# A change to a kernel

A Trainium2 kernel in raw Bass. Each change is traced through the code before it is run; then its result is given, and at the end why.

## The inputs

The reference program's inputs, by name, type and shape:

~~~text
x: float32 [50000, 160]
src: int32 [25000]
dst: int32 [25000]
edge_attr_10: float32 [25000, 10]
edge_attr_16: float32 [25000, 16]
edge_attr_4: float32 [25000, 4]
edge_attr_8: float32 [25000, 8]
node_vec1: float32 [50000, 1]
node_vec1_n2: float32 [50000, 1]
node_vec1_n3: float32 [50000, 1]
L0_gnn_W_sc_s: float32 [64, 64]
L0_gnn_W_sc_v: float32 [32, 32]
L0_gnn_W1_s: float32 [64, 64]
L0_gnn_W1_v: float32 [32, 32]
L0_gnn_W2_s: float32 [96, 64]
L0_gnn_W2_v: float32 [96, 32]
L0_gnn_W3: float32 [96, 1]
L0_gnn_fcW1: float32 [8, 64]
L0_gnn_fcW2: float32 [64, 192]
L1_gnn_W_si0: float32 [64, 64]
L1_gnn_W_si1: float32 [32, 32]
L1_gnn_W_l1_0: float32 [64, 64]
L1_gnn_W_l1_1: float32 [32, 32]
L1_gnn_W_l2_00: float32 [64, 64]
L1_gnn_W_l2_10: float32 [32, 64]
L1_gnn_W_l2_01: float32 [64, 32]
L1_gnn_W_l2_11: float32 [32, 32]
L1_gnn_W_fc1: float32 [10, 100]
L1_gnn_W_fc2: float32 [100, 192]
L2_gnn_Wfc1: float32 [16, 64]
L2_gnn_Wfc2: float32 [64, 192]
L2_gnn_Wsc0: float32 [64, 64]
L2_gnn_Wsc1: float32 [32, 32]
L2_gnn_Wl1_0: float32 [64, 64]
L2_gnn_Wl1_1: float32 [32, 32]
L2_gnn_Wl2_s: float32 [96, 64]
L2_gnn_Wl2_v: float32 [96, 32]
L2_gnn_Wa: float32 [96, 1]
L3_gnn_Ws_sc_a: float32 [64, 64]
L3_gnn_Wv_sc_a: float32 [32, 32]
L3_gnn_Ws_sc_c: float32 [64, 64]
L3_gnn_Wv_sc_c: float32 [32, 32]
L3_gnn_Ws_l1_a: float32 [64, 64]
L3_gnn_Wv_l1_a: float32 [32, 32]
L3_gnn_Ws_l1_c: float32 [64, 64]
L3_gnn_Wv_l1_c: float32 [32, 32]
L3_gnn_W_fc1: float32 [10, 100]
L3_gnn_W_fc2: float32 [100, 192]
L3_gnn_Ws_l2_a: float32 [96, 96]
L3_gnn_Wv_l2_a: float32 [96, 96]
L3_gnn_Ws_l2_c: float32 [96, 96]
L3_gnn_Wv_l2_c: float32 [96, 96]
L3_gnn_Ws_l3: float32 [96, 64]
L3_gnn_Wv_l3: float32 [96, 32]
~~~

## The kernel

This version passes the check below. Parts that the changes do not touch are left out, as marked.

~~~python
import numpy as np
import concourse.bass as bass
from concourse import mybir
from contextlib import ExitStack
N_NODES, N_EDGES = 50000, 25000
S, V = 64, 32
F = S + 3 * V
XW = F + 4
CH = 128
P = 128
BT = 4
NBLK = 100
NP = NBLK * BT * P
NPAIR = 98
NT = 2 * NPAIR
EP = NT * P
EA = 38
RING = 8
TRING = 4
SQRT_LAG = [2, 2, 2, 3]
APPLY_LAG = [4, 3, 3, 4]
STORE_LAG = [5, 4, 4, 5]
A_LEAD = [5, 2, 2, 2]
QUAD = 4
NRING = 8
X_EARLY = 4
OUT_LAG = 7
# ... lines 28 to 34 stand in the diff
W2C = T1 + 4 * V
W2C3 = 2 * (S + V + 4 * V)
# ... lines 37 to 40 left out
FAR = 262144.0
# ... lines 42 to 44 left out
SORT_COLS = 784
# ... lines 46 to 63 left out
    dict(fc1='L0_gnn_fcW1', fc2='L0_gnn_fcW2', s=['L0_gnn_W1_s'], v=['L0_gnn_W1_v'], cs=['L0_gnn_W_sc_s'],
         cv=['L0_gnn_W_sc_v'], l2s=['L0_gnn_W2_s'], l2v=['L0_gnn_W2_v'], ex='L0_gnn_W3'),
    dict(fc1='L1_gnn_W_fc1', fc2='L1_gnn_W_fc2', s=['L1_gnn_W_l1_0'], v=['L1_gnn_W_l1_1'], cs=['L1_gnn_W_si0'],
         cv=['L1_gnn_W_si1'], l2s=['L1_gnn_W_l2_00', 'L1_gnn_W_l2_10'], l2v=['L1_gnn_W_l2_01', 'L1_gnn_W_l2_11'],
         ex=None),
    dict(fc1='L2_gnn_Wfc1', fc2='L2_gnn_Wfc2', s=['L2_gnn_Wl1_0'], v=['L2_gnn_Wl1_1'], cs=['L2_gnn_Wsc0'],
         cv=['L2_gnn_Wsc1'], l2s=['L2_gnn_Wl2_s'], l2v=['L2_gnn_Wl2_v'], ex='L2_gnn_Wa'),
    dict(fc1='L3_gnn_W_fc1', fc2='L3_gnn_W_fc2', s=['L3_gnn_Ws_l1_a', 'L3_gnn_Ws_l1_c'],
         v=['L3_gnn_Wv_l1_a', 'L3_gnn_Wv_l1_c'], cs=['L3_gnn_Ws_sc_a', 'L3_gnn_Ws_sc_c'],
         cv=['L3_gnn_Wv_sc_a', 'L3_gnn_Wv_sc_c'], l2s=None, l2v=None, ex=None),
]
PACKED = [L["hid"] == 64 for L in LAYERS]
FC1C = [P if PACKED[l] else 2 * P for l in range(4)]
FC2C = [384 if PACKED[l] else 192 for l in range(4)]
WAT, WCOLS = [], 0
for l, L in enumerate(LAYERS):
    at = {}
    for key, width in (('fc1', FC1C[l]), ('fc2', FC2C[l]), ('w1', W1C * L["groups"])):
        at[key] = WCOLS
# ... lines 83 to 88 left out
def laid_out(w):
# ... lines 90 to 92 left out
    for l, L in enumerate(LAYERS):
        n, at, G = NAMES[l], WAT[l], L["groups"]
# ... lines 95 to 101 left out
        for key, tiles, of_s, of_v, width in (('w1', 2, 's', 'v', W1C), ('sc', BT, 'cs', 'cv', SCC)):
            for g in range(G):
                o = at[key] + width * g
                for t in range(tiles):
                    for piece in range(F // V):
                        row = t * F + V * piece
                        col = o + t * F + (S if row >= 4 * CH else 0)
                        if piece < 2:
                            block, of = slice(0, S), w[n[of_s][g]][V * piece:V * piece + V]
                        else:
                            block, of = slice(V * piece, V * piece + V), w[n[of_v][g]]
# ... lines 113 to 128 left out
def back(k, turn, lag, ring=RING):
    return (k - lag) % ring, turn + (k - lag) // ring
def steps(eng, first, last, steady, body, ring=RING):
# ... lines 132 to 139 left out
def within(q, lo, hi):
    return lo <= q < hi if isinstance(q, int) else True
def wait(eng, sem, value):
    if isinstance(value, int) and value <= 0:
        return
    eng.wait_ge(sem, value)
# ... lines 146 to 152 stand in the diff
        def sb(name, shape, dt=f32):
            return ctx.enter_context(nc.sbuf_tensor(name, shape, dt))
        def sem(name):
            return ctx.enter_context(nc.semaphore(name))
        def sems(name, n):
            return [sem(f"{name}{i}") for i in range(n)]
        xtab = [nodes] + [nc.dram_tensor(f"x_after_{l}", (NP, F), f32, kind="Internal").ap() for l in range(3)]
        agg = nc.dram_tensor("aggregates", (NP, AW), f32, kind="Internal").ap()
# ... lines 161 to 171 stand in the diff
        dst_marks = sb("dst_marks", [P, NPAIR, 2, 4])
        dst_count = sb("dst_count", [P, NPAIR, 2])
        ident = sb("ident", [P, P])
        ones = sb("ones", [P, 1])
        eps = sb("eps", [P, 1])
        half_pi = sb("half_pi", [P, 1])
        weights = sb("weights", [P, WCOLS])
# ... lines 179 to 181 left out
        fc1, fc2, w1 = ([weights[:, WAT[l][key]:WAT[l][key] + n(l)] for l in range(4)] for key, n in (
# ... lines 183 to 185 left out
        meta = sb("meta", [P, RING, MW])
        xg = sb("xg", [P, XGR, XC])
        nT = sb("nT", [P, 2, 5 * P])
        xT = nT[:, :, 0:3 * P]
# ... lines 190 to 202 stand in the diff
        an = arena[:, 0:n1].rearrange("p (r t c) -> p r t c", r=NRING, t=BT)
# ... lines 204 to 210 stand in the diff
        std = sb("std", [P, NRING, BT])
        newton = sb("newton", [P, 2, BT])
        rstd = sb("rstd", [P, NRING, BT])
# ... lines 214 to 218 left out
        def part(a, n, rows=NPAIR):
            return arena[0:rows, a:a + n]
# ... lines 221 to 231 left out
        dst1 = part(3028, 256)
        src1 = part(3284, 256)
        prv1 = part(3540, 256)
# ... lines 235 to 258 stand in the diff
        passed = {e: passed_any for e in ("sp", "gp", "pe", "dve", "act")}
        filled = sem("filled")
# ... lines 261 to 269 left out
        rows_in, attr_in0, weights_in, gates_in = sem("rows_in"), sem("attr_in0"), sem("weights_in"), sem("gates_in")
        ident_ready = sem("ident_ready")
# ... lines 272 to 282 stand in the diff
        marks_in, index_ready, count_chain, dst_ready = sems("marks_in", XGR), sem("index_ready"), sem("count_chain"), sem("dst_ready")
        extra_gated, tot_summed = sem("extra_gated"), sem("tot_summed")
        meta_in, ea_in = sems("meta_in", RING), sems("ea_in", XGR)
        gathered, spread = sems("gathered", RING), sems("spread", RING)
        turned, turned_out = sem("turned"), sem("turned_out")
# ... lines 288 to 296 stand in the diff
        nturned, nturned_out, sc_ready = sem("nturned"), sem("nturned_out"), sem("sc_ready")
        abs_ready, first_added, attr_copied = sem("abs_ready"), sem("first_added"), sem("attr_copied")
# ... lines 299 to 311 left out
        def edge_count(l, q):
            return q + (l * NPAIR + 1)
# ... lines 314 to 330 left out
        def _(sp):
# ... lines 332 to 336 left out
            sp.dma_start(pairs1, pair_rows(rec_pairs)).then_inc(rows_in, 16)
# ... lines 338 to 351 stand in the diff
                    if within(q, 0, NPAIR):
                        pair = q if isinstance(q, int) else sp.snap(q)
                        ea = rec_attr.rearrange("(q t p) c -> p q t c", t=2, p=P)
                        if l or within(q, RING, NPAIR):
                            wait(sp, spread[k], slot_count(l, k, turn - 1) * 32)
# ... lines 357 to 359 left out
                        wait(sp, turned, edge_count(l, q - XGR))
                        alone(sp, passed["sp"])
                        sp.dma_start(xg[:, k % XGR, EA_AT:XC].rearrange("p (t c) -> p t c", t=2)[:, :, 0:L["rad"]],
# ... lines 363 to 369 stand in the diff
                else:
                    sp.wait_ge(sc_ready, 2 * NBLK * l)
                sp.dma_start(sc[l], self_rows[:, WAT[l]['sc']:WAT[l]['sc'] + SCC * L["groups"]]).then_inc(sc_in, 16)
# ... lines 373 to 380 left out
                def row_load(b, k):
                    at = b if isinstance(b, int) else sp.snap(b)
                    sp.dma_start(xn[:, place(k)], xrows[bass.ds(at, 1)].rearrange("o p c -> (o p) c")).then_inc(x_in[k], 16)
# ... lines 384 to 388 left out
                for k in range(X_EARLY):
# ... lines 390 to 398 stand in the diff
                        wait(sp, x_added, b + ({0: 1, 3: NBLK + 1}[l] - NRING) if not isinstance(b, int) or b >= NRING else 0)
                    elif not isinstance(b, int) or b >= NRING:
                        wait(sp, sc_ready, 2 * (b + (l * NBLK + 1 - NRING)))
                    alone(sp, passed["sp"])
                    sp.dma_start(an[:, k].rearrange("p t c -> p (t c)"),
                                 arows[bass.ds(at, 1)].rearrange("o p c -> (o p) c")).then_inc(a_in[k], 16)
                def node_loads(b, k, turn):
# ... lines 406 to 408 left out
                    if l == 3 and within(b, OUT_LAG, NBLK + OUT_LAG):
                        kk, tt = back(k, turn, OUT_LAG, NRING)
# ... lines 411 to 415 left out
                        sp.dma_start(out_rows[bass.ds(done, 1)].rearrange("o p c -> (o p) c"), xn[:, place(kk)]).then_inc(stored[kk], 16)
# ... lines 417 to 428 left out
        def _(gp):
            gp.memset(ident[:, :], 0.0).then_inc(ident_ready, 1)
# ... lines 431 to 439 left out
            with gp.If(unsorted > 0):
                gp.iota(sort_a.bitcast(i32), pattern=[[1, SORT_COLS]], base=0, channel_multiplier=0).then_inc(iota_ready, 1)
                gp.iota(sort_s[:, 0:1].bitcast(i32), pattern=[[0, 1]], base=0, channel_multiplier=1).then_inc(iota_ready, 1)
# ... lines 443 to 449 stand in the diff
                    gp.dma_start(sort_pair, pairs[bass.ds(t * P, P), :]).then_inc(sort_io, 16)
                    gp.dma_start(sort_attr, eattr[bass.ds(t * P, P), :]).then_inc(sort_io, 16)
# ... lines 452 to 460 left out
            gp.engine_nop().then_inc(records_ready, 1)
            gp.wait_ge(meta_ready, 1)
            for l in range(4):
                def edge_moves(q, k, turn):
                    if within(q, 0, NPAIR):
                        gp.wait_ge(meta_in[k], slot_count(l, k, turn) * 16)
                        wait(gp, turned, edge_count(l, q - XGR))
                        if l == 0:
                            wait(gp, y_ready, edge_count(l, q - XGR))
# ... lines 470 to 476 left out
                    if within(q, 6, NPAIR + 6):
                        kk, tt = back(k, turn, 6)
# ... lines 479 to 562 left out
                def gate_and_add(b, k, turn):
# ... lines 564 to 579 left out
                    row = an[:, k, :, 2:AW]
# ... lines 581 to 588 left out
                def add_both(b, k, turn):
                    kk, tt = back(k, turn, 1, NRING)
# ... lines 591 to 596 left out
                    if within(b, 1, NBLK + 1):
# ... lines 598 to 604 left out
                        gp.tensor_tensor(x[:, 2:4], x[:, 2:4], second[:, kk % XGR, 2:4], ALU.add).then_inc(second_added, 1)
# ... lines 606 to 616 left out
        def _(pe):
            pe.wait_ge(ident_ready, 2)
            pe.wait_ge(viol_ready, 1)
            nc.tensor.matmul(bank[0][0:1, 0:1], viol, ones[0:NPAIR, 0:1], start=True, stop=True).then_inc(viol_summed, 1)
            for t in range(2):
                last = nc.tensor.transpose(bank[1][:, t * NPAIR:(t + 1) * NPAIR], dst0[:, t * P:(t + 1) * P],
                                           ident[0:NPAIR, 0:NPAIR])
            last.then_inc(cols_turned, 1)
            pe.wait_ge(fields_ready, 1)
# ... lines 626 to 639 stand in the diff
                last = nc.tensor.transpose(bank[6][0:96, 96 * j:96 * j + 96], raw[0:96, o + 96 * j:o + 96 * j + 96],
                                           ident[0:96, 0:96])
            last.then_inc(l2_done, 1)
            pe.wait_ge(l2_copied, 1)
            for g in range(2):
# ... lines 645 to 647 left out
                for c, row, first, end in V_BLOCKS:
                    v = strip + P + MF + first - row
# ... lines 650 to 655 stand in the diff
                L = LAYERS[l]
# ... lines 657 to 659 left out
                def edge_products(q, k, turn):
                    k2 = k % 2
                    given, made = within(q, 0, NPAIR), within(q, 1, NPAIR + 1)
                    sent, mapped = within(q, 3, NPAIR + 3), within(q, 4, NPAIR + 4)
                    if given:
                        pe.wait_ge(gathered[k], slot_count(l, k, turn) * 32)
                        pe.wait_ge(ea_in[k % XGR], given_count(l, k, turn) * 16)
                        wait(pe, turned_out, edge_count(l, q - 1))
                        for c in range(3):
# ... lines 669 to 692 stand in the diff
                            rows_of = lambda a, e: w2[l][:, a:e]
                            first = T1
                        else:
                            if t == 0:
                                wait(pe, tot_out[1], edge_count(l, q - 5))
                            else:
                                pe.wait_ge(tot_out[0], edge_count(l, q - 4))
                            part_of = lambda a, e: by_group(tb[t][:, 0:AW3])[:, :, a:e]
# ... lines 701 to 709 stand in the diff
                    if made:
                        k1 = (k - 1) % 2
                        pe.wait_ge(h_act, edge_count(l, q - 1))
                        wait(pe, wy_ready, edge_count(l, q - 2))
# ... lines 714 to 721 left out
                        if G == 1:
                            wait(pe, f_free, edge_count(l, q - 2))
# ... lines 724 to 727 left out
                        else:
                            wait(pe, f_summed, q - 1)
# ... lines 730 to 748 left out
                def node_products(b, k, turn):
                    kk, tt = back(k, turn, 1, NRING)
                    has_new, has_old = within(b, 0, NBLK), within(b, 1, NBLK + 1)
                    if has_new:
                        to = two_banks[k % 2]
# ... lines 754 to 812 left out
        def _(act):
# ... lines 814 to 820 left out
            for run in range(Z_FIRST):
                wait(act, zeroed[run % Z_OPEN], 16 * (run // Z_OPEN))
                clear(run)
            act.wait_ge(meta_ready, 1)
            act.wait_ge(weights_ready, 1)
            for l in range(4):
# ... lines 827 to 829 left out
                def edge_copies(q, k, turn):
                    k2 = k % 2
# ... lines 832 to 835 left out
                    if within(q, 0, NPAIR):
# ... lines 837 to 848 stand in the diff
                        if t == 0 and (l or within(q, 8, NPAIR + 8)):
                            wait(act, spread[k], slot_count(l, k, turn - 1) * 32)
                        if l < 2:
                            last = nc.scalar.activation(tot[:, kk % TRING, t, 0:AW], tb[t][:, 0:AW], ACT.Copy)
                        elif l == 2:
                            nc.scalar.activation(of_extra[:, t:t + 1], tb[t][:, 0:1], ACT.Copy,
                                                 scale=meta[:, kk, 18 + 3 * t:19 + 3 * t]).then_inc(extra_gated, 1)
# ... lines 856 to 883 left out
                def sines(b, k):
                    four = slice(k, k + QUAD)
# ... lines 886 to 893 left out
                def node_copies(b, k, turn):
                    if l < 3 and within(b, STORE_LAG[l], NBLK + STORE_LAG[l]):
                        kk, tt = back(k, turn, STORE_LAG[l], NRING)
# ... lines 897 to 910 left out
                    if l == 3 and within(b, 1, NBLK + 1):
                        kk, tt = back(k, turn, 1, NRING)
# ... lines 913 to 922 left out
                    if l and within(b, SQRT_LAG[l], NBLK + SQRT_LAG[l]):
                        kk, tt = back(k, turn, SQRT_LAG[l], NRING)
                        act.wait_ge(mv_ready, node_count(l, b - SQRT_LAG[l]))
                        nc.scalar.activation(std[:, kk, :], mv[:, kk, :, 1], ACT.Sqrt, bias=eps[:, :]).then_inc(std_ready, 1)
                    if within(b, APPLY_LAG[l], NBLK + APPLY_LAG[l]):
                        kk, tt = back(k, turn, APPLY_LAG[l], NRING)
                        act.wait_ge(shift_ready, node_count(l, b - APPLY_LAG[l]))
                        for t in range(BT):
                            row = xn[:, place(kk), t * F:(t + 1) * F]
# ... lines 932 to 936 left out
        def _(dve):
            count = [0]
            def link(ins):
                count[0] += 1
                ins.then_inc(chain, 1)
                dve.wait_ge(chain, count[0])
            link(nc.vector.memset(prev0, -1))
            dve.engine_nop().then_inc(filled, 1)
            nc.vector.memset(blank, 0.0).then_inc(blank_ready, 1)
# ... lines 946 to 952 stand in the diff
            nc.vector.tensor_copy(dst0, pairs0.rearrange("q (e c) -> q e c", c=2)[:, :, 1])
            nc.vector.tensor_copy(prv0[:, 0:1], prev0[:, 1:2])
            link(nc.vector.tensor_copy(prv0[:, 1:256], pairs0.rearrange("q (e c) -> q e c", c=2)[:, 0:255, 1]))
            link(nc.vector.tensor_tensor(less0, dst0, prv0, ALU.is_lt))
            nc.vector.tensor_reduce(viol, less0, AX.X, ALU.max).then_inc(viol_ready, 1)
# ... lines 958 to 964 left out
            with dve.If(unsorted > 0):
                dve.wait_ge(iota_ready, 2)
                edge, rank, lesser, equal, start = (sort_s[:, c:c + 1] for c in (1, 2, 3, 4, 5))
                nc.vector.tensor_copy(sort_iota, sort_a.bitcast(i32)).then_inc(sort_chain, 1)
                nc.vector.tensor_copy(edge, sort_s[:, 0:1].bitcast(i32)).then_inc(sort_chain, 1)
# ... lines 970 to 974 left out
                with dve.Fori(0, NT) as t:
                    n = [0]
                    def then(ins, at):
                        ins.then_inc(sort_chain, 1)
                        dve.wait_ge(sort_chain, at)
                        alone(dve, passed["dve"])
                    b0 = t * per + 2
                    then(nc.vector.tensor_copy(sort_s[:, 6:7], dall[:, bass.ds(t, 1)]), b0 + 1)
                    then(nc.vector.memset(rank, 0.0), b0 + 2)
# ... lines 984 to 990 stand in the diff
                        then(nc.vector.scalar_tensor_tensor(out=sort_a, in0=sort_iota, scalar=start, in1=sort_b,
                                                            op0=ALU.is_lt, op1=ALU.mult), b1 + 4)
                        then(nc.vector.tensor_reduce(equal, sort_a, AX.X, ALU.add), b1 + 5)
# ... lines 994 to 997 left out
                    nc.vector.tensor_copy(sort_s[:, 8:9].bitcast(i32), rank).then_inc(pos_ready, 1)
# ... lines 999 to 1003 left out
            dve.engine_nop().then_inc(rows_blank, 1)
            dve.wait_ge(rows_in, 48)
            two = lambda ap: ap.rearrange("q (e c) -> q e c", c=2)
            nc.vector.tensor_copy(dst1, two(pairs1)[:, :, 1])
            nc.vector.tensor_copy(src1, two(pairs1)[:, :, 0])
# ... lines 1009 to 1042 stand in the diff
            in_place = lambda ap, c: scaled(ap, ap, c)
            for l, L in enumerate(LAYERS):
# ... lines 1045 to 1057 left out
            strips = l2_rows[0:MF, :].rearrange("p (g c) -> p g c", g=2)
            for j, at in ((0, 0), (1, P + MF)):
# ... lines 1060 to 1069 stand in the diff
                def scale_self():
                    dve.wait_ge(sc_in, 16 * (l + 1))
                    for g in range(G):
                        for t in range(BT):
# ... lines 1074 to 1076 left out
                            last = in_place(sc[l][:, s_end:s_end + 3 * V], L["scv"])
                    last.then_inc(sc_scaled, 1)
                def edge_vectors(q, k, turn):
# ... lines 1080 to 1122 stand in the diff
                    if G == 1:
                        dve.wait_ge(gathered[k], slot_count(l, k, turn) * 32)
                        wait(dve, msg_ready, edge_count(l, q - 1))
                        if l == 0:
                            pair = q if isinstance(q, int) else dve.snap(q)
                            nc.vector.tensor_copy(meta[:, k, 14:16], xg[:, k % XGR, 0:2])
                            nc.vector.tensor_copy(meta[:, k, 16:18], xg[:, k % XGR, 2 * XW - 4:2 * XW - 2]).then_inc(src_attr, 1)
# ... lines 1130 to 1136 left out
                    else:
                        y = sh
                        wait(dve, msg_ready, edge_count(l, q - 1))
# ... lines 1140 to 1159 left out
                    nc.vector.tensor_tensor(dprod[:, :, :, :], wy[:, k2, :, 1:4, S:96], fv, ALU.mult).then_inc(dprod_ready, 1)
# ... lines 1161 to 1164 left out
                    if G == 1:
                        last.then_inc(f_free, 1)
# ... lines 1167 to 1175 stand in the diff
                    base = b * 2 + 2 * l * NBLK
                    kk, tt = back(k, turn, 1, NRING)
                    ka = (k - 2) % NRING if k % 2 == 0 else 0
                    stt = nc.vector.scalar_tensor_tensor
# ... lines 1180 to 1184 left out
                    for n in range(3):
                        ops += [lambda: stt(out=a, in0=y, scalar=-0.5, in1=v, op0=ALU.mult, op1=ALU.mult),
                                lambda: nc.vector.tensor_tensor(c, a, y, ALU.mult),
                                lambda to=y if n < 2 else found: stt(out=to, in0=c, scalar=1.5, in1=y, op0=ALU.add, op1=ALU.mult)]
# ... lines 1189 to 1294 left out
                if l == 1:
                    dve.wait_ge(marks_kept, NPAIR)
                    done = [0]
                    def then(ins):
# ... lines 1299 to 1312 stand in the diff
                    then(nc.vector.reciprocal(dst_count[:, :, :], dst_count[:, :, :]))
                    then(nc.vector.tensor_tensor(dst_count[:, :, :], dst_count[:, :, :], dst_count[:, :, :], ALU.mult))
# ... lines 1315 to 1317 left out
                    dve.engine_nop().then_inc(dst_ready, 1)
def kernel(**inputs):
# ... lines 1320 to 1327 left out
    wide = np.concatenate([marks, np.zeros((N_NODES, 1), np.float32)], axis=1)
# ... lines 1329 to 1349 left out
~~~

## The check

Each version is built for the chip and then run in the instruction-level simulator with its race detector on. The run must end, and the outputs must be finite and agree with the reference within bounds. A version can fail by a data race, a semaphore race, a deadlock, NaN or inf, wrong values, a read of memory that it has not written, or a refusal by the build. The simulator fills memory that was never written with NaN and refuses most reads of bytes that still belong to an earlier tile.

## Change 1, to the kernel above

~~~diff
--- before.py
+++ after.py
@@ -28,7 +28,7 @@
 XGR = 4
 AW = 2 + F
 AW3 = 2 * F
-MW = 26
+MW = 24
 MF = 96
 MC = 4 * MF
 T1 = 2 + S + V
@@ -146,7 +146,7 @@
 def alone(eng, passed):
     eng.sem_inc(passed, 1)
 def build(nc, nodes, front, back_rows, gate_rows, pairs, first4, eattr, main, small, self_rows, mark_rows, out):
-    f32, i32 = mybir.dt.float32, mybir.dt.int32
+    f32, i32, bf16 = mybir.dt.float32, mybir.dt.int32, mybir.dt.bfloat16
     ALU, ACT, AX = mybir.AluOpType, mybir.ActivationFunctionType, mybir.AxisListType
     ctx = ExitStack()
     with ctx:
@@ -161,11 +161,11 @@
         rec_pairs = nc.dram_tensor("sorted_pairs", (EP, 2), i32, kind="Internal").ap()
         rec_attr = nc.dram_tensor("sorted_attr", (EP, EA), f32, kind="Internal").ap()
         rec_first4 = nc.dram_tensor("sorted_first4", (EP, 4), f32, kind="Internal").ap()
-        dst_row = nc.dram_tensor("sorted_dst", (1, EP), f32, kind="Internal").ap()
+        flag_row = nc.dram_tensor("run_flags", (1, EP), bf16, kind="Internal").ap()
         dst_row0 = nc.dram_tensor("given_dst", (1, EP), f32, kind="Internal").ap()
-        same_all = sb("same_all", [P, EP])
+        wide = sb("wide", [P, EP])
+        flags_all = wide[:, 0:EP // 2].bitcast(bf16)
         meta_all = sb("meta_all", [P, NPAIR, MW])
-        dst_col = sb("dst_col", [P, NPAIR, 2])
         dst_index = sb("dst_index", [P, NPAIR, 2], i32)
         index_ring = sb("index_ring", [P, XGR, 2], i32)
         mark_ring = sb("mark_ring", [P, XGR, 2, 4])
@@ -190,13 +190,12 @@
         yv = sb("yv", [P, 2, 2, 4])
         msg = sb("msg", [P, 2, 2, 4, MF])
         dprod = sb("dprod", [P, 2, 3, 32])
-        carry = sb("carry", [P, 4, 3])
         arena = sb("arena", [P, NRING * BT * (F + AW)])
-        o1, o2, o3, o4 = 512, 512 + 4 * 384, 512 + 4 * 384 + 4 * F, 512 + 4 * 384 + 4 * F + 4 * MC
+        o1, o2, o3, o4 = 512, 512 + 4 * 384, 512 + 4 * 384 + 4 * F, 512 + 4 * 384 + 4 * F + 2 * 3 * 2 * P
         hT = arena[:, 0:o1].rearrange("p (b c) -> p b c", b=2)
         wy = arena[:, o1:o2].rearrange("p (b t h c) -> p b t h c", b=2, t=2, h=4)
         fsum = arena[:, o2:o3].rearrange("p (b t c) -> p b t c", b=2, t=2)
-        aggT = arena[:, o3:o4].rearrange("p (b t h e) -> p b t h e", b=2, t=2, h=3)
+        aggT = arena[:, o3:o4].rearrange("p (b h e) -> p b h e", b=2, h=3)
         tot = arena[:, o4:o4 + TRING * 2 * (2 + AW3)].rearrange("p (r t c) -> p r t c", r=TRING, t=2)
         n1 = NRING * BT * AW
         n2 = n1 + NRING * BT * F
@@ -204,7 +203,7 @@
         xn = arena[:, n1:n2].rearrange("p (r c) -> p r c", r=NRING)
         place = lambda k: (k + NRING - X_EARLY) % NRING
         assert o4 + TRING * 2 * (2 + AW3) <= n1 + place(0) * BT * F
-        second = same_all[:, 0:XGR * BT * F].rearrange("p (r t c) -> p r t c", r=XGR, t=BT)
+        second = wide[:, EP // 2:EP // 2 + XGR * BT * F].rearrange("p (r t c) -> p r t c", r=XGR, t=BT)
         attr = sb("attr", [P, NRING, BT, 3])
         stats = sb("stats", [P, 2, BT, 6])
         mv = sb("mv", [P, NRING, BT, 2])
@@ -235,24 +234,23 @@
         nxt1 = part(3796, 1)
         same1 = part(3800, 256)
         idx1 = part(4056, 256)
-        goes_on = part(4312, 2)
-        comes_in = part(4314, 2)
-        one_run = part(4316, 2)
-        later1 = part(4320, 256)
+        flag1 = part(4312, P).bitcast(bf16)
+        later1 = part(7020, 256)
+        run1 = part(6200, 256)
+        count1 = part(6456, 256)
+        count_in = part(6712, 1)
         sort_iota = arena[:, 4580:4580 + SORT_COLS]
         sort_a = arena[:, 5364:5364 + SORT_COLS]
         sort_b = arena[:, 6148:6148 + SORT_COLS]
         sort_s = arena[:, 6932:6948]
         sort_pair = arena[:, 6948:6950].bitcast(i32)
         sort_attr = arena[:, 6952:6952 + EA]
-        attr_rows = same_all[0:NPAIR, 4096:4096 + 256 * 4]
+        attr_rows = wide[0:NPAIR, EP // 2:EP // 2 + 256 * 4]
         blank = arena[:, 7424:7424 + ZN]
         raw = nT[:, :, :].rearrange("p b c -> p (b c)")[:, 0:SMALL]
-        flags1 = part(6200, 4 * P).rearrange("q (f e) -> q f e", f=4)
+        count_last, count_whole, count_past = (part(6720 + NPAIR * n, NPAIR, 1) for n in range(3))
         L2_STRIP = P + 3 * MF
         l2_rows = arena[:, 5364:5364 + 2 * L2_STRIP]
-        count_last, count_run, count_in, count_on = (weights[0:1, n * NT:(n + 1) * NT] for n in range(4))
-        assert 4 * NT <= WAT[1]['fc1']
         two_banks = [ctx.enter_context(nc.psum_tensor(f"bank{i}", [P, 1024], f32)) for i in range(4)]
         bank = [two_banks[i // 2][:, (i % 2) * 512:(i % 2) * 512 + 512] for i in range(8)]
         passed_any = sem("passed")
@@ -272,11 +270,11 @@
         chain = sem("chain")
         fields_ready, cols_turned = sem("fields_ready"), sem("cols_turned")
         l2_done, l2_copied = sem("l2_done"), sem("l2_copied")
-        dst_out, dst_in, weights_ready, same_ready = sem("dst_out"), sem("dst_in"), sem("weights_ready"), sem("same_ready")
-        dst_in_first = sem("dst_in_first")
+        flags_out, flags_in, weights_ready = sem("flags_out"), sem("flags_in"), sem("weights_ready")
+        flags_in_first = sem("flags_in_first")
         meta_ready = sem("meta_ready")
-        CHAIN_DST = 7
-        counted, last_in = sem("counted"), sem("last_in")
+        CHAIN_FLAGS = 9
+        counts_ready, counts_turned = sem("counts_ready"), sem("counts_turned")
         blank_ready = sem("blank_ready")
         zeroed = sems("zeroed", Z_OPEN)
         marks_kept = sem("marks_kept")
@@ -288,9 +286,8 @@
         h_ready, h_act, f_ready, w_ready = sem("h_ready"), sem("h_act"), sem("f_ready"), sem("w_ready")
         y_ready, wy_ready, dprod_ready, msg_ready = sem("y_ready"), sem("wy_ready"), sem("dprod_ready"), sem("msg_ready")
         fa_out, f_summed, f_free = sem("fa_out"), sem("f_summed"), sem("f_free")
-        summed, summed_out = sems("summed", 2), sems("summed_out", 2)
+        msg_turned, scanned = sem("msg_turned"), sem("scanned")
         tot_ready, tot_out = sems("tot_ready", 2), sems("tot_out", 2)
-        carried, mended = sem("carried"), sems("mended", 2)
         half_done = sem("half_done")
         TRIG_OPS, ROOT_OPS = 7, 12
         x_in, a_in, stored = sems("x_in", NRING), sems("a_in", NRING), sems("stored", NRING)
@@ -338,14 +335,14 @@
             sp.dma_start(prev1[1:NPAIR, :], pair_rows(rec_pairs)[0:NPAIR - 1, 510:512]).then_inc(rows_in, 16)
             sp.dma_start(next1[0:NPAIR - 1, :], pair_rows(rec_pairs)[1:NPAIR, 0:2]).then_inc(rows_in, 16)
             sp.dma_start(attr_rows, pair_rows(rec_first4)).then_inc(attr_in0, 16)
-            sp.wait_ge(chain, CHAIN_DST)
-            sp.dma_start(dst_row.rearrange("o (q e) -> (o q) e", q=NPAIR), dst1).then_inc(dst_out, 16)
-            sp.wait_ge(dst_out, 16)
+            sp.wait_ge(chain, CHAIN_FLAGS)
+            sp.dma_start(flag_row.rearrange("o (q e) -> (o q) e", q=NPAIR), flag1).then_inc(flags_out, 16)
+            sp.wait_ge(flags_out, 16)
             piece = EP // 7
-            def bring_dst(c, landed):
-                sp.dma_start(same_all[:, c * piece:(c + 1) * piece], dst_row[:, c * piece:(c + 1) * piece].to_broadcast([P, piece]))\
+            def bring_flags(c, landed):
+                sp.dma_start(flags_all[:, c * piece:(c + 1) * piece], flag_row[:, c * piece:(c + 1) * piece].to_broadcast([P, piece]))\
                     .then_inc(landed, 16)
-            bring_dst(0, dst_in_first)
+            bring_flags(0, flags_in_first)
             for l in range(4):
                 L = LAYERS[l]
                 def edge_loads(q, k, turn):
@@ -363,7 +360,7 @@
                                      ea[:, bass.ds(pair, 1), :, L["at"]:L["at"] + L["rad"]]
                                      .rearrange("p o t c -> p (o t) c")).then_inc(ea_in[k % XGR], 16)
                         if l == 0 and isinstance(q, int) and RING - 1 <= q < RING + 5:
-                            bring_dst(1 + (q - (RING - 1)), dst_in)
+                            bring_flags(1 + (q - (RING - 1)), flags_in)
                 if l == 0:
                     sp.wait_ge(meta_ready, 1)
                     sp.wait_ge(attr_moved, 16)
@@ -390,9 +387,6 @@
                     row_load(k, k)
                 for k in range(RING):
                     sp.wait_ge(spread[k], 32 * slot_uses[k] * (l + 1))
-                if l == 1:
-                    sp.wait_ge(counted, NPAIR)
-                    sp.dma_start(count_last, dst_count[P - 1:P, :, :].rearrange("p q t -> p (q t)")).then_inc(last_in, 16)
                 def aggregate_load(b, k):
                     at = b if isinstance(b, int) else sp.snap(b)
                     if l in (0, 3):
@@ -443,7 +437,7 @@
                 gp.dma_start(dst_row0.rearrange("o (q e) -> (o q) e", q=NPAIR), dst0).then_inc(sort_dma, 16)
                 gp.wait_ge(sort_dma, 16)
                 gp.wait_ge(attr_moved, 16)
-                gp.dma_start(same_all[:, :].rearrange("p (a n) -> p a n", n=EP // 4),
+                gp.dma_start(wide[:, :].rearrange("p (a n) -> p a n", n=EP // 4),
                              dst_row0.rearrange("o (a n) -> o a n", n=EP // 4).to_broadcast([P, 4, EP // 4])).then_inc(bcast_in, 16)
                 gp.sem_inc(ranks_free, 1)
                 with gp.Fori(0, NT) as t:
@@ -626,14 +620,14 @@
             pe.wait_ge(attr_in0, 16)
             rows = attr_rows.rearrange("q (t e c) -> q t e c", t=2, c=4)
             cols = [f[:, t * P:(t + 1) * P] for f in (src1, idx1, dst1) for t in range(2)]
-            cols += [flags1[:, t, :] for t in range(2)]
             cols += [rows[:, t, :, c] for t in range(2) for c in range(4)]
-            cols += [flags1[:, 2 + t, :] for t in range(2)]
             for n, c in enumerate(cols):
                 o = (n % 4) * NPAIR
-                to = bank[2 + n // 4] if n < 16 else bank[0]
-                last = nc.tensor.transpose(to[:, o:o + NPAIR], c, ident[0:NPAIR, 0:NPAIR])
+                last = nc.tensor.transpose(bank[2 + n // 4][:, o:o + NPAIR], c, ident[0:NPAIR, 0:NPAIR])
             last.then_inc(cols_turned, 1)
+            pe.wait_ge(counts_ready, 1)
+            nc.tensor.transpose(bank[0][0:1, 0:NPAIR], count1[:, 255:256], ident[0:NPAIR, 0:NPAIR])
+            nc.tensor.transpose(bank[0][0:1, P:P + NPAIR], run1[:, 255:256], ident[0:NPAIR, 0:NPAIR]).then_inc(counts_turned, 1)
             o = L2_AT
             pe.wait_ge(weights_in, 32)
             for j in range(4):
@@ -650,6 +644,12 @@
                     last = nc.tensor.matmul(bank[7][:, at + S + V * c:at + S + V * (c + 1)], l2_rows[0:MF, v:v + P],
                                             raw[0:MF, o + 448:o + 480], start=True, stop=True)
             last.then_inc(l2_done, 1)
+            pe.wait_ge(counts_ready, 2)
+            nc.tensor.matmul(bank[0][0:NPAIR, 2 * P:2 * P + 1], count_past, ones[0:1, 0:1], start=True, stop=True).then_inc(counts_turned, 1)
+            pe.wait_ge(counts_ready, 3)
+            for t in range(2):
+                last = nc.tensor.transpose(bank[1][:, t * NPAIR:(t + 1) * NPAIR], count1[:, t * P:(t + 1) * P], ident[0:NPAIR, 0:NPAIR])
+            last.then_inc(counts_turned, 1)
             pe.wait_ge(weights_ready, 1)
             pe.wait_ge(meta_ready, 1)
             for l in range(4):
@@ -669,24 +669,16 @@
                             last = nc.tensor.transpose(bank[0][:, c * P:(c + 1) * P], xg[:, k % XGR, 4 + c * CH:4 + (c + 1) * CH], ident[:, :])
                         last.then_inc(turned, 1)
                     if sent:
-                        here = [((q - 3) * 2 + t) * P for t in range(2)]
-                        if not isinstance(q, int):
-                            here = [pe.snap(at) for at in here]
                         pe.wait_ge(msg_ready, edge_count(l, q - 3))
-                        if l == 0:
-                            pe.wait_ge(same_ready, (q - 2) * 2)
+                        wait(pe, scanned, edge_count(l, q - 4))
                         for t in range(2):
-                            wait(pe, summed_out[t], edge_count(l, q - 4))
-                            wait(pe, mended[t], edge_count(l, q - 4))
-                            alone(pe, passed["pe"])
                             words = msg[:, (k - 3) % 2, t].rearrange("p h f -> p (h f)")
                             for c in range(3):
-                                last = nc.tensor.matmul(bank[5 + t][:, c * P:(c + 1) * P], words[:, c * P:(c + 1) * P],
-                                                        same_all[:, bass.ds(here[t], P)], start=True, stop=True)
-                            last.then_inc(summed[t], 1)
+                                at = (c % 2) * 2 * P + t * P
+                                last = nc.tensor.transpose(bank[5 + c // 2][:, at:at + P], words[:, c * P:(c + 1) * P], ident[:, :])
+                        last.then_inc(msg_turned, 1)
                     def second_map(t):
-                        pe.wait_ge(summed_out[t], edge_count(l, q - 4))
-                        pe.wait_ge(mended[t], edge_count(l, q - 4))
+                        pe.wait_ge(scanned, edge_count(l, q - 4))
                         if G == 1:
                             wait(pe, tot_out[t], edge_count(l, q - 5))
                             part_of = lambda a, e: tb[t][:, a:e]
@@ -701,9 +693,9 @@
                             rows_of = lambda a, e: w2[l].rearrange("p (g c) -> p g c", g=2)[:, :, a:e]
                             first = S + V
                         mm = nc.tensor.matmul
-                        mm(part_of(0, first), aggT[:, k2, t, 0, :], rows_of(0, first), start=True, stop=False)
-                        mm(part_of(first, first + 2 * V), aggT[:, k2, t, 2, :], rows_of(first + 2 * V, first + 4 * V), start=False, stop=False)
-                        mm(part_of(first - V, first + V), aggT[:, k2, t, 1, :], rows_of(first, first + 2 * V), start=False, stop=True)\
+                        mm(part_of(0, first), aggT[:, k2, 0, t * P:(t + 1) * P], rows_of(0, first), start=True, stop=False)
+                        mm(part_of(first, first + 2 * V), aggT[:, k2, 2, t * P:(t + 1) * P], rows_of(first + 2 * V, first + 4 * V), start=False, stop=False)
+                        mm(part_of(first - V, first + V), aggT[:, k2, 1, t * P:(t + 1) * P], rows_of(first, first + 2 * V), start=False, stop=True)\
                             .then_inc(tot_ready[t], 1)
                     if mapped:
                         second_map(0)
@@ -837,12 +829,6 @@
                         act.wait_ge(turned, edge_count(l, q))
                         wait(act, f_ready, edge_count(l, q - 2))
                         nc.scalar.activation(xT[:, k2, :], bank[0][:, 0:3 * P], ACT.Copy).then_inc(turned_out, 1)
-                    if within(q, 3, NPAIR + 3):
-                        for t in range(2):
-                            act.wait_ge(summed[t], edge_count(l, q - 3))
-                            wait(act, tot_ready[t], edge_count(l, q - 5))
-                            sums = bank[5 + t][:, 0:MC].rearrange("p (h e) -> p h e", h=3)
-                            nc.scalar.activation(aggT[:, (k - 3) % 2, t, :, 1:P], sums[:, :, 1:P], ACT.Copy).then_inc(summed_out[t], 1)
                     def totals(t):
                         kk, tt = back(k, turn, 4)
                         act.wait_ge(tot_ready[t], edge_count(l, q - 4))
@@ -946,7 +932,6 @@
             nc.vector.memset(ones[:, :], 1.0)
             nc.vector.memset(half_pi[:, :], float(np.pi / 2))
             nc.vector.memset(eps[:, :], EPS)
-            nc.vector.memset(carry[:, :, :], 0.0)
             nc.vector.memset(xg[:, :, :], 0.0)
             link(nc.vector.memset(meta_all[:, :, 14:MW], 0.0))
             dve.wait_ge(given_in, 32)
@@ -984,7 +969,7 @@
                     then(nc.vector.tensor_copy(start, edge), b0 + 3)
                     with dve.Fori(0, CH) as c:
                         b1 = t * per + c * 7 + 5
-                        cols = same_all[:, bass.ds(c * SORT_COLS, SORT_COLS)]
+                        cols = wide[:, bass.ds(c * SORT_COLS, SORT_COLS)]
                         then(nc.vector.tensor_scalar(sort_a, cols, sort_s[:, 6:7], None, ALU.is_lt), b1 + 1)
                         then(nc.vector.tensor_reduce(lesser, sort_a, AX.X, ALU.add), b1 + 2)
                         then(nc.vector.tensor_scalar(sort_b, cols, sort_s[:, 6:7], None, ALU.is_equal), b1 + 3)
@@ -1009,34 +994,27 @@
             nc.vector.tensor_copy(nxt1, next1[:, 1:2])
             nc.vector.tensor_copy(prv1[:, 0:1], prev1[:, 1:2])
             link(nc.vector.tensor_copy(prv1[:, 1:256], two(pairs1)[:, 0:255, 1]))
-            assert count[0] == CHAIN_DST
             link(nc.vector.tensor_tensor(same1, dst1, prv1, ALU.is_equal))
-            by_tile = lambda ap: ap.rearrange("q (t e) -> q t e", t=2)
-            nc.vector.tensor_tensor(goes_on[:, 0:1], dst1[:, P - 1:P], dst1[:, P:P + 1], ALU.is_equal)
-            nc.vector.tensor_tensor(goes_on[:, 1:2], dst1[:, 2 * P - 1:2 * P], nxt1, ALU.is_equal)
-            nc.vector.tensor_copy(comes_in, by_tile(same1)[:, :, 0])
-            link(nc.vector.tensor_tensor(one_run, by_tile(dst1)[:, :, 0], by_tile(dst1)[:, :, P - 1], ALU.is_equal))
-            nc.vector.memset(by_tile(same1)[:, :, 0], 0.0)
-            wide = lambda ap: ap[:, :, None].to_broadcast([NPAIR, 2, P])
-            nc.vector.tensor_copy(flags1[:, 0:2, :], wide(comes_in))
-            nc.vector.tensor_tensor(flags1[:, 2:4, :], wide(comes_in), wide(one_run), ALU.mult)
-            for t in range(2):
-                last = nc.vector.tensor_scalar(later1[:, t * P:(t + 1) * P], dst1[:, t * P:(t + 1) * P],
-                                               dst1[:, (t + 1) * P - 1:(t + 1) * P], goes_on[:, t:t + 1], ALU.is_equal, ALU.mult)
-            link(last)
-            link(nc.vector.tensor_tensor(same1, same1, later1, ALU.max))
-            link(nc.vector.scalar_tensor_tensor(out=idx1, in0=same1, scalar=FAR, in1=dst1, op0=ALU.mult, op1=ALU.add))
+            nc.vector.tensor_copy(flag1, same1)
+            nc.vector.tensor_copy(later1[:, 0:255], same1[:, 1:256])
+            link(nc.vector.tensor_tensor(later1[:, 255:256], dst1[:, 255:256], nxt1, ALU.is_equal))
+            assert count[0] == CHAIN_FLAGS
+            link(nc.vector.scalar_tensor_tensor(out=idx1, in0=later1, scalar=FAR, in1=dst1, op0=ALU.mult, op1=ALU.add))
             dve.engine_nop().then_inc(fields_ready, 1)
+            nc.vector.memset(count_past, 0.0)
+            link(nc.vector.memset(later1, 1.0))
+            link(nc.vector.tensor_tensor_scan(count1, same1, later1, 0.0, ALU.mult, ALU.add))
+            link(nc.vector.memset(later1, 0.0))
+            link(nc.vector.tensor_tensor_scan(run1, same1, later1, 1.0, ALU.mult, ALU.add))
+            dve.engine_nop().then_inc(counts_ready, 1)
             dve.wait_ge(cols_turned, 2)
             four = lambda b: b[:, 0:4 * NPAIR].rearrange("p (f q) -> p f q", f=4)
             by_field = lambda ap: ap.rearrange("p q f -> p f q")
             nc.vector.tensor_copy(by_field(meta_all[:, :, 0:4].bitcast(i32)), four(bank[2]))
-            nc.vector.tensor_copy(by_field(dst_col[:, :, :]), four(bank[3])[:, 0:2])
             nc.vector.tensor_copy(by_field(dst_index[:, :, :]), four(bank[3])[:, 0:2])
-            nc.vector.tensor_copy(by_field(meta_all[:, :, 4:6]), four(bank[3])[:, 2:4])
-            nc.vector.tensor_copy(by_field(meta_all[:, :, 24:26]), four(bank[0])[:, 0:2])
-            nc.vector.tensor_copy(by_field(meta_all[:, :, 6:10]), four(bank[4]))
-            link(nc.vector.tensor_copy(by_field(meta_all[:, :, 10:14]), four(bank[5])))
+            nc.vector.tensor_copy(by_field(meta_all[:, :, 6:8]), four(bank[3])[:, 2:4])
+            nc.vector.tensor_copy(by_field(meta_all[:, :, 8:12]), four(bank[4]))
+            link(nc.vector.tensor_copy(by_field(meta_all[:, :, 12:14]), four(bank[5])[:, 0:2]))
             dve.engine_nop().then_inc(meta_ready, 1)
             dve.wait_ge(weights_in, 32)
             scaled = lambda to, of, c: nc.vector.tensor_scalar(to, of, float(c), None, ALU.mult)
@@ -1060,10 +1038,22 @@
                 last = nc.vector.tensor_copy(strips[:, :, at:at + MF],
                                              bank[6][0:MF, 2 * j * MF:2 * (j + 1) * MF].rearrange("p (g c) -> p g c", g=2))
             last.then_inc(l2_copied, 1)
+            dve.wait_ge(counts_turned, 1)
+            nc.vector.tensor_copy(count_last, bank[0][0:1, 0:NPAIR])
+            link(nc.vector.tensor_copy(count_whole, bank[0][0:1, P:P + NPAIR]))
+            link(nc.vector.tensor_tensor_scan(count_past[:, 1:NPAIR], count_whole[:, 0:NPAIR - 1], count_last[:, 0:NPAIR - 1],
+                                              0.0, ALU.mult, ALU.add))
+            dve.engine_nop().then_inc(counts_ready, 1)
+            dve.wait_ge(counts_turned, 2)
+            link(nc.vector.tensor_copy(count_in, bank[0][0:NPAIR, 2 * P:2 * P + 1]))
+            link(nc.vector.scalar_tensor_tensor(out=count1, in0=run1, scalar=count_in, in1=count1, op0=ALU.mult, op1=ALU.add))
+            dve.engine_nop().then_inc(counts_ready, 1)
             dve.wait_ge(l2_done, 2)
             link(scaled(w2[3][:, :], bank[7][:, 0:W2C3], LAYERS[3]["conv"]))
+            dve.wait_ge(counts_turned, 3)
+            link(nc.vector.tensor_copy(dst_count[:, :, :].rearrange("p q t -> p t q"),
+                                       bank[1][:, 0:2 * NPAIR].rearrange("p (t q) -> p t q", t=2)))
             dve.engine_nop().then_inc(weights_ready, 1)
-            dflat = dst_col[:, :, :].rearrange("p q t -> p (q t)")
             for l in range(4):
                 L = LAYERS[l]
                 G = L["groups"]
@@ -1080,43 +1070,35 @@
                     k2 = k % 2
                     if isinstance(q, int) and q == 4:
                         scale_self()
-                    if l == 0 and within(q, 0, NPAIR):
-                        dve.wait_ge(dst_in_first, 16)
-                        if not isinstance(q, int) or q >= 14:
-                            dve.wait_ge(dst_in, 96)
-                        for t in range(2):
-                            tile = q * 2 + t
-                            cols = same_all[:, tile * P:(tile + 1) * P] if isinstance(q, int) else same_all[:, bass.ds(tile * P, P)]
-                            of = dflat[:, tile:tile + 1] if isinstance(q, int) else dflat[:, bass.ds(tile, 1)]
-                            nc.vector.tensor_scalar(cols, cols, of, None, ALU.is_equal).then_inc(same_ready, 1)
                     if l == 3 and within(q, 4, NPAIR + 4):
                         kk, tt = back(k, turn, 4)
                         dve.wait_ge(tot_out[1], edge_count(l, q - 4))
                         alone(dve, passed["dve"])
                         nc.vector.tensor_tensor(tot[:, kk % TRING, :, 2:AW], tot[:, kk % TRING, :, 2:AW],
                                                 tot[:, kk % TRING, :, AW:AW + F], ALU.add).then_inc(tot_summed, 1)
-                    if l == 1 and within(q, 0, NPAIR):
-                        pair = q if isinstance(q, int) else dve.snap(q)
-                        cols = same_all[:, q * (2 * P):(q + 1) * (2 * P)] if isinstance(q, int) else same_all[:, bass.ds(q * (2 * P), 2 * P)]
-                        nc.vector.tensor_reduce(dst_count[:, bass.ds(pair, 1), :].rearrange("p o t -> p (o t)"),
-                                                cols.rearrange("p (t e) -> p t e", t=2), AX.X, ALU.add).then_inc(counted, 1)
-                    def mend(t):
-                        kk, tt = back(k, turn, 2)
-                        dve.wait_ge(summed_out[t], edge_count(l, q - 2))
-                        wait(dve, tot_ready[t], edge_count(l, q - 4))
-                        wait(dve, carried, 2 * (q + l * NPAIR) - (4 - t))
+                    def running_sums():
+                        slot = k2
+                        dve.wait_ge(msg_turned, edge_count(l, q - 2))
+                        if l == 0:
+                            dve.wait_ge(flags_in_first, 16)
+                            if not isinstance(q, int) or q >= 16:
+                                dve.wait_ge(flags_in, 96)
+                        for t in range(2):
+                            wait(dve, tot_ready[t], edge_count(l, q - 4))
+                        wait(dve, scanned, edge_count(l, q - 3))
                         alone(dve, passed["dve"])
-                        sums = bank[5 + t][:, 0:MC].rearrange("p (h e) -> p h e", h=3)
-                        stt = nc.vector.scalar_tensor_tensor
-                        at = 2 * (kk % 2) + t
-                        stt(out=carry[:, (at + 1) % 4, :], in0=carry[:, at, :], scalar=meta[:, kk, 24 + t:25 + t], in1=sums[:, :, P - 1],
-                            op0=ALU.mult, op1=ALU.add).then_inc(carried, 1)
-                        stt(out=aggT[:, kk % 2, t, :, 0], in0=carry[:, at, :], scalar=meta[:, kk, 4 + t:5 + t], in1=sums[:, :, 0],
-                            op0=ALU.mult, op1=ALU.add).then_inc(mended[t], 1)
+                        row = (q - 2) * (2 * P)
+                        if not isinstance(q, int):
+                            row = dve.snap(row)
+                        for c in range(3):
+                            turned_msg = bank[5 + c // 2][:, (c % 2) * 2 * P:(c % 2 + 1) * 2 * P]
+                            before = 0.0 if isinstance(q, int) and q == 2 else aggT[:, 1 - slot, c, 2 * P - 1:2 * P]
+                            last = nc.vector.tensor_tensor_scan(aggT[:, slot, c, :], flags_all[:, bass.ds(row, 2 * P)], turned_msg,
+                                                                before, ALU.mult, ALU.add)
+                        last.then_inc(scanned, 1)
+                    if within(q, 2, NPAIR + 2):
+                        running_sums()
                     if not within(q, 0, NPAIR):
-                        if within(q, 2, NPAIR + 2):
-                            mend(0)
-                            mend(1)
                         return
                     dve.wait_ge(meta_in[k], slot_count(l, k, turn) * 16)
                     sh = meta[:, k, 6:14].rearrange("p (t c) -> p t c", t=2)
@@ -1167,9 +1149,6 @@
                     dve.wait_ge(dprod_ready, edge_count(l, q))
                     nc.vector.tensor_reduce(msg[:, k2, :, 0, S:MF], dprod[:, :, :, :].rearrange("p t d v -> p t v d"),
                                             AX.X, ALU.add).then_inc(msg_ready, 1)
-                    if within(q, 2, NPAIR):
-                        mend(0)
-                        mend(1)
                 steps(dve, 0, NPAIR + (4 if l == 3 else 2), EDGE_STEADY if l else FIRST_STEADY, edge_vectors)
                 def node_vectors(b, k, turn):
                     k2 = k % 2
@@ -1299,14 +1278,6 @@
                         done[0] += 1
                         ins.then_inc(count_chain, 1)
                         dve.wait_ge(count_chain, done[0])
-                    dve.wait_ge(last_in, 16)
-                    by_pair = lambda row: row.rearrange("p (q t) -> p q t", t=2)
-                    nc.vector.tensor_copy(by_pair(count_in), meta_all[0:1, :, 4:6])
-                    then(nc.vector.tensor_copy(by_pair(count_on), meta_all[0:1, :, 24:26]))
-                    then(nc.vector.tensor_tensor_scan(count_run, count_on, count_last, 0.0, ALU.mult, ALU.add))
-                    then(nc.vector.tensor_tensor(count_run[:, 0:NT - 1], count_run[:, 0:NT - 1], count_in[:, 1:NT], ALU.mult))
-                    firsts = dst_count[0:1, :, :].rearrange("p q t -> p (q t)")[:, 1:NT]
-                    then(nc.vector.tensor_tensor(firsts, firsts, count_run[:, 0:NT - 1], ALU.add))
                     per_tile = meta_all[:, :, 18:24].rearrange("p q (t c) -> p q t c", t=2)
                     a_dst, c_dst, s_dst = (dst_marks[:, :, :, c] for c in range(3))
                     then(nc.vector.tensor_scalar(dst_count[:, :, :], dst_count[:, :, :], 1.0, None, ALU.max))
~~~

### Trace

1. The hunks, in order.
- `MW` goes from 26 to 24; `bf16` is named.
- `dst_row` becomes `flag_row` (bf16); `same_all` becomes `wide`; `flags_all` is its first half as bf16; `dst_col` and `carry` go.
- `aggT` becomes `[2, 3, 256]`; `second` and `attr_rows` move to `wide` column `EP // 2`.
- New arena parts: `flag1`, `run1`, `count1`, `count_in`, `count_last`, `count_whole`, `count_past`; `later1` moves.
- New semaphores: `flags_*`, `counts_ready`, `counts_turned`, `msg_turned`, `scanned`; `CHAIN_FLAGS = 9`.
- SP stores and broadcasts the flags; its `count_last` DMA goes.
- PE turns 14 columns, not 18, adds count work in banks 0 and 1, and transposes `msg` into banks 5 and 6.
- ACT loses its `aggT` copy.
- DVE adds flag and count scans, remaps `meta_all`, replaces `mend` by `running_sums`, and drops the layer-1 count block.

2. Do arena parts overlap while live? In words: `flag1` 4312–4440, `run1` 6200–6456, `count1` 6456–6712, `count_in` 6712, the three count rows 6720–7014, `later1` 7020–7276, `blank` from 7424. `l2_rows` ends at 5364 + 832 = 6196. `o4` = 2688 + 1536 = 4224 as before, so `tot` spans 4224–6800. It covers `flag1`, `run1` and `count1`. ACT writes `tot` after `tot_ready`, which follows `scanned`, `flags_in_first` and `flags_out`. The counts are consumed before `weights_ready`. SBUF shrinks slightly. No live overlap remains.

3. `wide`: EP = 25088, so `flags_all` takes words 0–12544 and holds 25088 bf16. `attr_rows` takes 12544–13568 and `second` 12544–15104. The flag DMAs touch neither. The sort's DVE reads of `wide` precede chain value 9, which SP waits for.

4. Chain count: the `prv1` link was 7, `same1` is 8, the `later1[:, 255:256]` link is 9. This agrees with `CHAIN_FLAGS`. The Trainium skill, "PSUM — Partial Sum Buffer", gives VectorE a strict FIFO queue, and the `flag1` copy stands ahead of link 9. Each later read of `later1`, `count1`, `run1` and `count_past` has a link between it and its writer.

5. Does the count handshake cycle? DVE raises `counts_ready` to 1 before `dve.wait_ge(cols_turned, 2)`. PE answers `counts_turned` 1, `l2_done` 1, waits `l2_copied`, gives `l2_done` 2, and waits `counts_ready` 2. DVE gives `l2_copied`, then 2; PE gives turned 2; DVE gives 3; PE gives turned 3; DVE gives `weights_ready`. Every bank 0 write of the count handshake follows a link at or after the previous bank 0 read. Bank 1 is written while DVE reads bank 7, a different bank. The chain ends without a cycle.

6. Count values: `count1` is the run length so far inside a pair, and `run1` is 1 while the run came in from the pair before. `count_past[q] = whole[q-1] * past + last[q-1]`, with column 0 left at 0 by the memset. At a run's last edge `count1` holds the full count. `idx1` adds `FAR` where `later1` is 1, so only that last edge scatters. The two agree.

7. Edge loop, layer 0. DVE q=2 waits `msg_turned` ≥ 1, which PE gives at its step 3 after `msg_ready` ≥ 1 from DVE q=0. It writes slot 0 with `before = 0.0`. DVE q=3 waits `scanned` ≥ 1 and reads slot 0 column 255. PE step 4 waits `scanned` ≥ 1 before it overwrites banks 5 and 6, and `second_map` reads `aggT[:, 0]`, pair 0. DVE q=4 rewrites slot 0 after `wait(dve, tot_ready[t], edge_count(l, q - 4))` = 1. At q=50, pair 48 uses slot 0 and row 12288. At q=99, pair 97 reads flags 24832–25088. PE step q+1 needs only `msg_ready` of q−2 and `scanned` of q−3, both from earlier DVE steps, so moving the block to the head of the step closes no printed cycle. The removed ACT waits guarded only its own `aggT` write.

8. Banks: c=0 goes to bank 5 columns 0–256, c=1 to 256–512, c=2 to bank 6 columns 0–256, tile t at offset 128t. The scan reads the same ranges, and they match `aggT[:, slot, c, t*P:(t+1)*P]`. The scan has one PSUM tensor input, one SBUF bf16 input and an fp32 output; the skill's PSUM page allows one PSUM tensor input. On mixed input dtypes in a scan the Trainium skill does not say. The definition of `tb` is left out.

9. Flag pieces: 3584 edges are 14 pairs. Pair 14 is scanned at q=16, where `dve.wait_ge(flags_in, 96)` takes the full count of six DMAs issued at SP q=7..12. Pairs 0–13 lie under `flags_in_first`.

10. Who writes each column of `meta_all`? After the change: 0:4 from bank 2, 6:8 from bank 3, 8:12 from bank 4, 12:14 from bank 5, and 14:24 by `memset(meta_all[:, :, 14:MW], 0.0)`. The mapping is right: n=6..13 are the eight attribute columns. Columns 4:6 were written only by the removed `tensor_copy(by_field(meta_all[:, :, 4:6]), four(bank[3])[:, 2:4])`. No printed line writes them now.

11. Are 4:6 still read? The compute readers in `mend` and the count block are gone. The ring `meta` is `[P, RING, MW]`, as wide as a `meta_all` row. Its fill is counted as `slot_count(l, k, turn) * 16`, one DMA per slot use. That one count gates GpSimd's gathers and DVE's `meta[:, k, 6:14]`, and ACT reads `meta[:, kk, 18 + 3 * t]` from the same slot. In the passing version every column 0:26 had a writer before `meta_ready`, including the zero fill of columns filled only later. The DMA line itself falls in lines 357 to 359, which are left out. The printed shapes and the count of 16 describe one transfer serving columns on both sides of 4:6. A transfer of the row at q=0 of layer 0, right after `sp.wait_ge(meta_ready, 1)`, covers two never-written words on each partition.

12. Weighing. The semaphores, banks, slots and values of steps 2 to 9 close on quoted lines. The one open fault is the gap at `meta_all[:, :, 4:6]`, certain on every schedule if the slot fill spans the row, and met at the first edge load. No compute line uses those words, so the outputs would stay finite; the version passes if the fill skips the gap or the copy of unwritten bytes is tolerated. A build refusal of the bf16 scan input ranks lower. The forecast is a read of unwritten memory.

Verdict before the run: it reads memory that it has not written, or goes out of bounds (chance of passing: 42 in 100).

### Result

The version read memory that it had not written, or went out of bounds.

~~~text
RuntimeError: Attempt to read data for sbuf tensor meta_all (id: 7) accessed memory that's partially uninitialized
~~~

## Trying a fix

Steps 10 and 11 found this fault. The message's `meta_all` is the `[P, NPAIR, MW]` table whose columns 4:6 lost their only printed writer; "partially uninitialized" fits those two words per row. The slot fill, a left-out line, is likely the reader. A zero fill supplies them.

~~~diff
--- before.py
+++ after.py
@@ -934,4 +934,5 @@
             nc.vector.memset(eps[:, :], EPS)
             nc.vector.memset(xg[:, :, :], 0.0)
+            nc.vector.memset(meta_all[:, :, 4:6], 0.0)
             link(nc.vector.memset(meta_all[:, :, 14:MW], 0.0))
             dve.wait_ge(given_in, 32)
~~~

With 4:6 zeroed, every column 0:24 has a writer before `meta_ready`, so a whole-row fill reads written words. The new memset stands in front of a linked one, as the `xg` memset does, and adds no link, so `CHAIN_FLAGS` stays 9. No SBUF is added. The remaining risk is a second fault that the early stop hid, in the scans, the flag broadcasts or the moved waits; their printed orders and values close, so passing is more likely. Chance of passing: 76 in 100.

The patched version passed the check.

The run confirms that writing columns 4:6 of `meta_all` removes the refused read, and no further fault shows in the check; the patched version was not run on a chip. It does not show which line read the gap: the slot fill is a guess at a left-out line. The patch meets the check's rule, since the words are now written. No printed line computes with them, so it changes no printed result and likely only quiets the check. It gives up only one more memset on DVE and keeps the whole change.

## Why change 1 failed

The check's rule decides the case: the simulator refuses most reads of an SBUF tensor that cover unwritten bytes, this one included, whether or not the values are used later. Before the change, the removed copy from `four(bank[3])[:, 2:4]` wrote these columns ahead of the link before `meta_ready`.

On a chip the transfer would carry stale words into columns that no printed line uses, so likely only the checker objects (not run).

The trace in hindsight. One sentence of step 7 is false as worded: before it raises `msg_turned`, PE step q+1 also waits on `gathered[k]`, `ea_in` and `turned_out`, not only on `msg_ready` and `scanned`. That did not affect the verdict. Step 10 decided it and holds, by listing the writers of `meta_all` and finding 4:6 bare. Step 11 rested on a left-out line: it inferred a whole-row transfer from the shape of `meta` and the count of 16. The message fits that inference without naming the reader. Steps 2, 7 and 8 leaned partly on unprinted lines: the places of `pairs1`, `prev1` and `next1`, the waits around `msg_ready`, the definition of `tb`. Step 12 therefore says too much where it has steps 2 to 9 close on quoted lines. The list in step 2 of parts that `tot` covers is also short: 4224–6800 includes `count_in` at 6712 and the first 80 words of `count_last`, which are likewise consumed before `weights_ready`. The result settles both escapes of step 12: a read does cover the gap, and it is refused. The patched version keeps the bf16 scan input and passes, so the build accepts it; that settles nothing about the chip. The chance of 42 was high.

To carry over. When a change drops a field from a packed SBUF record such as `meta_all` and leaves the other offsets in place, list the writers column by column and check whether the record is still moved as a whole row, since the simulator refuses a read of the unwritten gap even if no compute line uses it.
